# A change to a kernel

A Trainium2 kernel in raw Bass. Each change is traced through the code before it is run; then its result is given, and at the end why.

## The inputs

The reference program's inputs, by name, type and shape:

~~~text
x: float32 [4096, 128]
adj: float32 [4096, 4096]
L0_gnn_W_proj: float32 [128, 128]
L0_gnn_b_proj: float32 [128]
L0_gnn_W_gcn: float32 [128, 128]
L0_gnn_b_gcn: float32 [128]
L0_ffn_Wg: float32 [8, 128]
L0_ffn_bg: float32 [8]
L0_ffn_W1: float32 [8, 512, 128]
L0_ffn_b1: float32 [8, 512]
L0_ffn_W2: float32 [8, 128, 512]
L0_ffn_b2: float32 [8, 128]
~~~

## The kernel

This version passes the check below. Parts that the changes do not touch are left out, as marked.

~~~python
import numpy as np
import concourse.bass as bass
from concourse import mybir
from contextlib import ExitStack
P = 128
# ... lines 6 to 13 stand in the diff
    ALU, ACT, AX = mybir.AluOpType, mybir.ActivationFunctionType, mybir.AxisListType
    N, D = x.shape
    C = N // P
    TOPK = 350
    EPS = 1e-5
    E, H = b2.shape[0], w1.shape[2]
    HB = H // P
    NB = N // IW
    NK = C // CK
    NBUF = 4
    R = 4
    SEG = P // R
    STEPS = 15
    SUB = IW // P
# ... lines 28 to 36 stand in the diff
    AT_ADD, AT_NORM, AT_TURN, AT_COPY, AT_GATE = 2, 4, 4, 6, 6
# ... lines 38 to 43 left out
    NOWHERE = 1 << 20
    xs = nc.dram_tensor("routed_rows", (E * RS + TS, ROW), fp32).ap()
    ys = nc.dram_tensor("expert_rows", (2 * N, D), fp32).ap()
    ctx = ExitStack()
    with ctx:
        ctx.enter_context(nc.allow_low_precision(reason="counts of at most 128 are exact"))
        def sb(name, shape, dt=fp32):
            return ctx.enter_context(nc.sbuf_tensor(name, shape, dt))
        def sem(name):
            return ctx.enter_context(nc.semaphore(name))
        xres = sb("xres", [P, C, D])
        g_sb = sb("g_sb", [P, C, D])
# ... lines 56 to 62 stand in the diff
        aug = sb("aug", [P, 2, 2, SUB, ROW])
        xnt = sb("xnt", [P, IW])
        t_flat = tbuf[:, :, :, :].rearrange("p a b c -> p (a b c)")
        HC = C // 2
        xnorm = [w.bitcast(fp32).rearrange("p (c d) -> p c d", d=D)
                 for w in (w2h[:, :, :, :].rearrange("p e b d -> p (e b d)"),
                           w2l[:, :, :, :].rearrange("p e b d -> p (e b d)"))]
        xnorm_t = feat_t
# ... lines 71 to 91 stand in the diff
        bg_sb = sb("bg_sb", [P, 1])
# ... lines 93 to 101 stand in the diff
        stats = sb("stats", [P, C, 6])
        mean = sb("mean", [P, C])
        var = sb("var", [P, C])
        rstd = sb("rstd", [P, C])
# ... lines 106 to 147 left out
        p1 = sb("p1", [P, SUB])
        dest = sb("dest", [P, 2, C], i32)
        place = sb("place", [P, Q, E])
# ... lines 151 to 170 stand in the diff
        ps_x2, ps_xn = bank[4], bank[5]
        ps_gate = bank[6][:, 0:SUB * E]
# ... lines 173 to 175 left out
        ps_tie = bank[7][:, 8:10]
        ps_flag = bank[7][:, 16:18]
# ... lines 178 to 188 stand in the diff
        s_dve = sem("s_dve")
        s_xn1 = sem("s_xn1")
        s_tr = sem("s_tr")
# ... lines 192 to 194 left out
        s_gp = sem("s_gp")
# ... lines 196 to 216 left out
        s_spare = sem("s_spare")
# ... lines 218 to 233 left out
        class RouteSems:
            def __init__(self, v):
# ... lines 236 to 238 left out
                self.ns = sem("s_ns" + v)
# ... lines 240 to 245 stand in the diff
                self.df = sem("s_df" + v)
# ... lines 247 to 251 left out
                self.scat = [sem(f"s_scat{i}" + v) for i in range(2)]
        early, general = RoundSems("_early"), RoundSems("_general")
        routed, rerouted = RouteSems(""), RouteSems("_again")
        fixed_early = sem("s_fixed_early")
        s_padb = sem("s_padb")
        s_padd = sem("s_padd")
        s_padr = sem("s_padr")
        s_tab = sem("s_tab")
# ... lines 260 to 267 stand in the diff
        s_y = sem("s_y")
        s_yo = sem("s_yo")
        s_sc = [sem(f"s_sc{i}") for i in range(NX)]
        s_yl = [sem(f"s_yl{i}") for i in range(NK)]
        s_sum = sem("s_sum")
        s_out = sem("s_out")
        def fetch_rows(eng, f, r):
            eng.wait_ge(f.ids, r + 1)
            eng.sem_inc(s_spare, 1)
            for q in range(R):
                row = eng.value_load(ids[0:1, q:q + 1], min_val=0, max_val=N - 1)
                eng.dma_start(rowval[q * SEG:(q + 1) * SEG, :], adj_rows[bass.ds(row, 1), :]
# ... lines 280 to 286 stand in the diff
            eng.sem_inc(s_spare, 1)
            return eng.value_load(redo_i[0:1, 0:1], min_val=0, max_val=N)
        def read_rounds(eng):
            eng.wait_ge(s_nr, 1)
            eng.sem_inc(s_spare, 1)
# ... lines 292 to 314 left out
        def _(sp):
# ... lines 316 to 318 left out
            for n in range(NCH):
                if n >= NBUF:
                    sp.wait_ge(s_sq, n - NBUF + 1)
# ... lines 322 to 329 stand in the diff
                sp.dma_start(xres[:, :, :], x.rearrange("(c p) d -> p c d", p=P)).then_inc(s_xre, 16)
# ... lines 331 to 336 left out
                for i in range(2):
                    sp.wait_ge(rerouted.scat[i], NB // 2 * Q * 16)
# ... lines 339 to 376 stand in the diff
                                 ys[k * N + g * IW:k * N + (g + 1) * IW, :].rearrange("(c p) d -> p c d", p=P)
                                 ).then_inc(s_yl[g], 16)
            sp.wait_ge(s_out, NK * 16)
        @block.gpsimd
        def _(pool):
            links = [0]
            def link(ins):
                links[0] += 1
                ins.then_inc(s_pool, 1)
                pool.wait_ge(s_pool, links[0])
# ... lines 387 to 392 stand in the diff
            for i in range(2):
# ... lines 394 to 400 stand in the diff
            link(pool.affine_select(out=same_row[:, :].rearrange("p (r s) -> p r s", r=R),
                                    in_=ones_bf[:, :].rearrange("p (r s) -> p r s", r=R),
                                    compare_op=ALU.is_ge, fill=0.0, base=0, pattern=grid, channel_multiplier=1))
            link(pool.affine_select(out=same_row[:, :].rearrange("p (r s) -> p r s", r=R),
                                    in_=same_row[:, :].rearrange("p (r s) -> p r s", r=R),
                                    compare_op=ALU.is_ge, fill=0.0, base=SEG - 1, pattern=[[SEG, R], [0, SEG]],
                                    channel_multiplier=-1))
            link(pool.tensor_tensor(before_row[:, :], before[:, :], same_row[:, :], ALU.mult))
            pool.iota(rowid[:, :], [[P, C]], base=1, channel_multiplier=1)
# ... lines 410 to 424 stand in the diff
            pool.tensor_copy(base[:, :], base_i[:, :])
# ... lines 426 to 428 left out
            pool.wait_ge(s_small, 80)
            link(pool.tensor_scalar(b2_f[:, :, :], b2_f[:, :, :], WS, 0.0, ALU.mult, ALU.add))
# ... lines 431 to 457 stand in the diff
                pool.wait_ge(rs.ax, i + 1)
                for k in range(2):
                    for cc in range(SUB):
                        pool.indirect_dma_start(
                            xs, bass.IndirectOffsetOnAxis(ap=slots[:, i % 2, k * SUB + cc:k * SUB + cc + 1], axis=0),
                            aug[:, i % 2, k, cc, :], None).then_inc(rs.scat[i % 2], 16)
# ... lines 464 to 470 stand in the diff
                if i:
# ... lines 472 to 489 left out
        def _(dve):
            chain = [s_dve, 0]
            def link(ins):
                chain[1] += 1
                ins.then_inc(chain[0], 1)
                dve.wait_ge(chain[0], chain[1])
# ... lines 496 to 570 left out
            def add_features(i, b, rs, scale=False):
# ... lines 572 to 576 left out
                for cc in range(SUB):
                    last = dve.bn_stats(stats[:, b * SUB + cc, :], xres[:, b * SUB + cc, :])
                if scale:
                    link(last)
# ... lines 581 to 595 stand in the diff
                                  gate_b[:, :].rearrange("p (o e) -> p o e", o=1).to_broadcast([P, SUB, E]), ALU.add
# ... lines 597 to 603 left out
            def choose_second(i, b, rs):
                first_of_max(masked[:, :, :], m2, oh[:, SUB:Q, :]).then_inc(rs.oh, 1)
                dve.tensor_tensor(ex[:, :], m2[:, :], m1[:, :], ALU.subtract).then_inc(rs.df, 1)
            def probabilities(i, b, rs):
                q = i % 2
                for k in range(2):
                    dve.tensor_copy(aug[:, q, k, :, D].bitcast(i32), dest[:, k, b * SUB:(b + 1) * SUB])
# ... lines 611 to 617 stand in the diff
                q = i % 2
# ... lines 619 to 622 left out
                if i >= 2:
                    dve.wait_ge(rs.scat[q], i // 2 * Q * 16)
                dve.tensor_reduce(slots[:, q, :], place[:, :, :], AX.X, ALU.add)
                dve.tensor_tensor(base[:, :], base[:, :], ps_total, ALU.add).then_inc(rs.sl, 1)
                dve.wait_ge(rs.sl, i + 1)
            def counts_out(ib):
                dve.wait_ge(s_pe, (ib + 1) * NK)
                dve.tensor_copy(count[:, ib * SUB:(ib + 1) * SUB], ps_cnt[ib % 2][:, 0:SUB]).then_inc(s_cnt, 1)
            def mark_positive(n):
# ... lines 632 to 635 left out
                dve.tensor_scalar(mark, abuf[:, n % NBUF, :, :].bitcast(i32), 1.0, None, ALU.min).then_inc(s_raw, 1)
                dve.wait_ge(s_raw, n + 1)
# ... lines 638 to 646 stand in the diff
                if n == FIX:
                    dve.wait_ge(s_const, 1)
# ... lines 649 to 651 left out
                    dve.tensor_tensor(key0[:, :], key0[:, :], rowidf[:, 0:SUB], ALU.mult).then_inc(s_key0, 1)
# ... lines 653 to 670 left out
                for i, b in enumerate(ORDER):
                    if n == START[i] + AT_ADD:
# ... lines 673 to 678 stand in the diff
                        choose_second(i, b, routed)
# ... lines 680 to 687 left out
            dve.tensor_reduce(flagged[:, 1:2], flags[:, 0:SUB], AX.X, ALU.add).then_inc(s_flagged, 1)
# ... lines 689 to 693 left out
            with dve.If(redo > 0):
# ... lines 695 to 717 left out
                dve.wait_ge(s_xre, 16)
# ... lines 719 to 724 stand in the diff
                    assign(b, rerouted)
                chain[:] = before_if
            dve.tensor_copy(pad_i[:, :], base[0:1, :]).then_inc(s_padr, 1)
            first = dve.tensor_tensor(tiles[:, :], base[0:1, :], base_i[0:1, :], ALU.subtract)
            link(first)
# ... lines 730 to 738 stand in the diff
            link(dve.tensor_tensor(jump, past,
                                   skip[:, :].rearrange("p (o e) -> p o e", o=1).to_broadcast(TT), ALU.mult))
            link(dve.tensor_reduce(tile_r[:, :], jump, AX.X, ALU.add))
# ... lines 742 to 769 stand in the diff
                link(dve.tensor_tensor(xb, xb, yin[:, g, 0, :, :], ALU.add))
                dve.tensor_tensor(xb, xb, yin[:, g, 1, :, :], ALU.add).then_inc(s_sum, 1)
        @block.scalar
        def _(act):
# ... lines 774 to 810 left out
            def features_out(f, r):
                act.wait_ge(f.fmm, r + 1)
                act.activation(fixrow[0:R, :], ps_fixrow, ACT.Copy).then_inc(f.frow, 1)
            def relu_rows(f, r):
                act.wait_ge(f.ft, r + 1)
                act.activation(fixed[:, :], ps_fixt[:, 0:R], ACT.Relu, bias=bg_sb[:, 0:1]).then_inc(f.fix, 1)
            def copy_norm(i, rs):
                q = i % 2
                act.wait_ge(rs.r2, i + 1)
# ... lines 820 to 827 stand in the diff
                act.activation(ex[:, :], ex[:, :], ACT.Exp).then_inc(rs.ex, 1)
            def feat_out(ib):
                act.wait_ge(s_pe, (ib + 1) * NK)
                act.activation(feat_t[:, ib * IW:(ib + 1) * IW], ps_feat[ib % 2][:, :], ACT.Relu,
                               bias=bg_sb[:, 0:1]).then_inc(s_ev, 1)
# ... lines 833 to 858 left out
            with act.If(redo > 0):
# ... lines 860 to 863 left out
                    relu_rows(general, r)
# ... lines 865 to 899 stand in the diff
            with act.Fori(1, NT // NX) as g:
                ffn_tiles(g, False)
            y_out(NT - 1, NX - 1, (NX - 1) % 2)
            for g in range(NK):
                act.wait_ge(s_sum, g + 1)
                act.dma_start(out[g * IW:(g + 1) * IW, :].rearrange("(c p) d -> p c d", p=P),
                              xres[:, g * CK:(g + 1) * CK, :]).then_inc(s_out, 16)
        @block.tensor
        def _(pe):
            def transposes(src, dst, done):
                for cc in range(CK):
                    last = pe.transpose(dst[:, cc * P:(cc + 1) * P], src(cc), ident[:, :])
                last.then_inc(done, 1)
            pe.wait_ge(s_ident, 1)
            pe.wait_ge(s_w, 64)
            for g in range(NK + 2):
# ... lines 916 to 926 left out
                if g >= 2:
# ... lines 928 to 930 left out
                    for cc in range(CK):
                        last = pe.matmul(ps_feat[g % 2][:, cc * P:(cc + 1) * P],
                                         h2t[:, g % 2, cc * P:(cc + 1) * P], wg_sb[:, :], start=True, stop=True)
# ... lines 934 to 939 stand in the diff
                pe.matmul(ps_ncand, same_row[:, :], ncand[:, :], start=True, stop=True).then_inc(f.tot, 1)
# ... lines 941 to 945 left out
            def turn_rows(f, r):
                pe.wait_ge(f.keep, r + 1)
                pe.transpose(ps_rowt, rowgt[:, :], ident[:, :]).then_inc(f.rt, 1)
            def row_features(f, r, cs=range(C)):
# ... lines 950 to 952 left out
                if cs[-1] == C - 1:
                    last.then_inc(f.fmm, 1)
            def turn_features(f, r):
                pe.wait_ge(f.frow, r + 1)
                pe.transpose(ps_fixt, fixrow[:, :], ident[:, :]).then_inc(f.ft, 1)
# ... lines 958 to 961 left out
            def normal_transpose(i, rs):
# ... lines 963 to 969 stand in the diff
                    pe.wait_ge(rs.sl, i)
                for cc in range(SUB):
                    dst = ps_gate[:, cc * E:(cc + 1) * E]
                    last = pe.matmul(dst, xnt[:, cc * P:(cc + 1) * P], gate_w[:, :], start=True, stop=True)
                last.then_inc(rs.r3, 1)
# ... lines 975 to 985 left out
            for n in range(END):
                if n < NCH:
# ... lines 988 to 997 left out
                    for s in range(SUB):
                        last = pe.matmul(ps_cnt[ib % 2][:, s:s + 1], ind[:, buf, 0, s * P:(s + 1) * P],
# ... lines 1000 to 1005 stand in the diff
                    total_ties(early, 0)
# ... lines 1007 to 1031 left out
            with pe.If(redo > 0):
# ... lines 1033 to 1041 left out
                for b in range(NB):
                    features_back(b, b, rerouted)
# ... lines 1044 to 1098 stand in the diff
def kernel(**inputs):
# ... lines 1100 to 1103 left out
    N = adj.shape[0]
    C = N // P
    w1, w2, b1 = a["L0_ffn_W1"], a["L0_ffn_W2"], a["L0_ffn_b1"]
    E, H, D = w1.shape
# ... lines 1108 to 1129 left out
~~~

## The check

Each version is built for the chip and then run in the instruction-level simulator with its race detector on. The run must end, and the outputs must be finite and agree with the reference within bounds. A version can fail by a data race, a semaphore race, a deadlock, NaN or inf, wrong values, a read of memory that it has not written, or a refusal by the build. The simulator fills memory that was never written with NaN and refuses most reads of bytes that still belong to an earlier tile. The race detector takes semaphore waits and drains, with what follows from them, as order. Queue order serves between TensorE's matmuls and transposes, except in the row-tile case below; on another engine it does not order a compute instruction's write after an earlier compute instruction's read, whatever the distance. It also counts as data races, when nothing orders them, two engines on one PSUM bank and 32-partition quadrant, reads included; two matmuls from different row tiles of one tiling mode into one bank and quadrant; and two Pool instructions in which different Q7 cores both read or both write the same 16 partitions, the cores being counted from each operand's start partition. A wait on an engine's compute instruction covers its earlier compute instructions. Most reads of SBUF or PSUM bytes last written under another tensor's name are refused, padding included.

## Change 1, to the kernel above

~~~diff
--- before.py
+++ after.py
@@ -6,8 +6,9 @@
 IW = 512
 CK = 4
 WS = 128.0
+WX = 16.0
 ROW = 130
-TS = 256
+TS = 128
 def gnn_moe_layer(nc, x, adj_tiles, adj_rows, w_proj, b_proj, w_gcn, b_gcn,
                   w_gate, b_gate, w1, b1, w2, b2, out):
     fp32, bf16, fp16, i32 = mybir.dt.float32, mybir.dt.bfloat16, mybir.dt.float16, mybir.dt.int32
@@ -28,9 +29,14 @@
     PIECES = [(0, C // 2), (C // 2, C)]
     Q = 2 * SUB
     RS = N + TS
-    NT = 2 * N // TS + E
-    NX = 8
+    NH = 2 * N // TS + E
+    NT = NH // 2
+    NX = 6
     AHEAD = 2
+    NHA = NH + 2 * AHEAD
+    PW = 512
+    NPC = E * H // PW
+    WAT = [1 + i for i in range(2 * NPC)]
     NCH = NB * NK
     ORDER = list(range(1, NB // 2 + 1)) + [0] + list(range(NB // 2 + 1, NB))
     START = [19, 27, 35, 43, 49, 55, 60, 67]
@@ -56,7 +62,7 @@
         feat_t = sb("feat_t", [P, N])
         w1h, w1l = sb("w1h", [P, E, H], fp16), sb("w1l", [P, E, H], fp16)
         w2h, w2l = sb("w2h", [P, E, HB, D], fp16), sb("w2l", [P, E, HB, D], fp16)
-        wstage = sb("wstage", [P, E * H // 2])
+        wstage = sb("wstage", [P, 4, PW])
         abuf = sb("abuf", [P, NBUF, CK, IW])
         tbuf = sb("tbuf", [P, NBUF, CK, IW])
         ind = sb("ind", [P, NBUF, CK, IW], bf16)
@@ -71,21 +77,22 @@
         h2t = aug[:, :, :, :, :].rearrange("p a b c d -> p (a b c d)")[:, 0:2 * IW].rearrange("p (a i) -> p a i", a=2)
         a_flat = abuf[:, :, :, :].rearrange("p a b c -> p (a b c)")
         xld = a_flat[:, 0:NX * 2 * ROW].rearrange("p (n s w) -> p n s w", n=NX, s=2)
-        ysb = a_flat[:, 2560:2560 + NX * TS].rearrange("p (n s d) -> p n s d", n=NX, s=2)
-        relu = t_flat[:, 0:2 * HB * TS].rearrange("p (q h s) -> p q h s", q=2, h=HB)
+        ysb = a_flat[:, 2560:2560 + NX * 2 * TS].rearrange("p (n s d) -> p n s d", n=NX, s=2)
         yin = t_flat.rearrange("p (g k c d) -> p g k c d", g=NK, k=2, d=D)
-        t_half = t_flat[:, 2 * HB * TS:].bitcast(fp16)
-        hh = t_half[:, 0:2 * HB * TS].rearrange("p (q h s) -> p q h s", q=2, h=HB)
-        hl = t_half[:, 2 * HB * TS:4 * HB * TS].rearrange("p (q h s) -> p q h s", q=2, h=HB)
-        xh = t_half[:, 4 * HB * TS:4 * HB * TS + 2 * TS].rearrange("p (q s) -> p q s", q=2)
-        xl = t_half[:, 4 * HB * TS + 2 * TS:4 * HB * TS + 4 * TS].rearrange("p (q s) -> p q s", q=2)
+        t_half = t_flat[:, 5632:8192].bitcast(fp16)
+        hh = t_half[:, 0:4 * HB * TS].rearrange("p (q h s) -> p q h s", q=2, h=HB)
+        hl = t_half[:, 4 * HB * TS:8 * HB * TS].rearrange("p (q h s) -> p q h s", q=2, h=HB)
+        xhl = t_half[:, 8 * HB * TS:8 * HB * TS + 8 * TS].rearrange("p (q v s) -> p q v s", q=2, v=2)
         ident = sb("ident", [P, P])
+        ident_h = sb("ident_h", [P, P], fp16)
+        fold = sb("fold", [P, P])
+        nrm = sb("nrm", [P, SUB, D])
         ones_f = sb("ones_f", [P, P])
         ones_bf = sb("ones_bf", [P, P], bf16)
         before = sb("before", [P, P], bf16)
         same_row = sb("same_row", [P, P], bf16)
         before_row = sb("before_row", [P, P], bf16)
-        ones_h = sb("ones_h", [2, P], fp16)
+        ones_h = sb("ones_h", [P, P], fp16)
         wp_sb = sb("wp_sb", [P, D])
         wg_sb = sb("wg_sb", [P, D])
         bp_sb = sb("bp_sb", [P, 1])
@@ -93,9 +100,11 @@
         gate_w = sb("gate_w", [P, E])
         gate_b = sb("gate_b", [P, E])
         b1_sb = sb("b1_sb", [P, E * HB])
-        b2_f = sb("b2_f", [2, E, D])
-        b2_h = sb("b2_h", [2, E, D], fp16)
-        b2_hl = sb("b2_hl", [2, E, D], fp16)
+        b1_f = sb("b1_f", [E * HB, P])
+        b1_h = sb("b1_h", [E * HB, 2, P], fp16)
+        b2_f = wstage[0:2, 0:2, :].rearrange("p a w -> p (a w)").rearrange("p (e d) -> p e d", e=E)
+        b2_h = wstage[0:2, 2, :].bitcast(fp16).rearrange("p (e d) -> p e d", e=E)
+        b2_hl = sb("b2_hl", [P, E, D], fp16)
         pidx = sb("pidx", [P, 1], i32)
         is_p1 = sb("is_p1", [2, 1])
         is_p0 = sb("is_p0", [2, 1])
@@ -151,20 +160,20 @@
         slots = sb("slots", [P, 2, Q], i32)
         base = sb("base", [P, E])
         base_i = sb("base_i", [P, E], i32)
-        pad = sb("pad", [P, 2, ROW])
-        tnum_i = sb("tnum_i", [1, NT + AHEAD, E], i32)
-        tnum = sb("tnum", [1, NT + AHEAD, E])
-        table = wstage[0:1, :].rearrange("o (k t e) -> o k t e", e=E, k=2)
-        past = table[:, 0, 0:NT + AHEAD, :]
-        jump = table[:, 1, 0:NT + AHEAD, :]
+        pad = sb("pad", [P, ROW])
+        tnum_i = sb("tnum_i", [1, NHA, E], i32)
+        tnum = sb("tnum", [1, NHA, E])
+        table = wstage[0:1, :, :].rearrange("o (k x) w -> o k (x w)", k=2).rearrange("o k (t e) -> o k t e", e=E)
+        past = table[:, 0, 0:NHA, :]
+        jump = table[:, 1, 0:NHA, :]
         tiles = sb("tiles", [1, E])
         tiles_i = sb("tiles_i", [1, E], i32)
         ends = sb("ends", [1, E])
         skip = sb("skip", [1, E])
-        tile_e = sb("tile_e", [1, NT + AHEAD])
-        tile_ei = sb("tile_ei", [1, NT + AHEAD], i32)
-        tile_r = sb("tile_r", [1, NT + AHEAD])
-        tile_ri = sb("tile_ri", [1, NT + AHEAD], i32)
+        tile_e = sb("tile_e", [1, NHA])
+        tile_ei = sb("tile_ei", [1, NHA], i32)
+        tile_r = sb("tile_r", [1, NHA])
+        tile_ri = sb("tile_ri", [1, NHA], i32)
         pad_i = sb("pad_i", [1, E], i32)
         bank = [ctx.enter_context(nc.psum_tensor(f"bank{i}", [P, 512], fp32)) for i in range(8)]
         ps_feat, ps_cnt = bank[0:2], bank[2:4]
@@ -178,11 +187,18 @@
         ps_rowt = bank[7][:, 128:256]
         ps_fixrow = bank[7][0:R, 256:256 + D]
         ps_fixt = bank[7][:, 384:384 + P]
+        ps_xt = [bank[4 + q][:, 0:2 * TS].bitcast(fp16) for q in range(2)]
         s_x = [sem(f"s_xpiece{i}") for i in range(len(PIECES))]
         s_w = sem("s_w")
         s_small = sem("s_small")
-        s_wst = sem("s_wst")
+        s_wst = [sem(f"s_wst{i}") for i in range(4)]
+        s_fold = sem("s_fold")
+        s_whi = sem("s_whi")
         s_split = sem("s_split")
+        s_b1t = sem("s_b1t")
+        s_b1 = sem("s_b1")
+        s_b1row = sem("s_b1row")
+        s_one = sem("s_one")
         s_const = sem("s_const")
         s_ident = sem("s_ident")
         s_pool = sem("s_pool")
@@ -240,6 +256,8 @@
                 self.xn = sem("s_xn" + v)
                 self.r2 = sem("s_r2" + v)
                 self.xt = sem("s_xt" + v)
+                self.hi = sem("s_hi" + v)
+                self.lo = sem("s_lo" + v)
                 self.ax = sem("s_ax" + v)
                 self.r3 = sem("s_r3" + v)
                 self.score = sem("s_score" + v)
@@ -260,8 +278,7 @@
         s_pads = sem("s_pads")
         s_xl = [sem(f"s_xl{i}") for i in range(NX)]
         s_xp = sem("s_xp")
-        s_xh = sem("s_xh")
-        s_xlo = sem("s_xlo")
+        s_xc = sem("s_xc")
         s_h = sem("s_h")
         s_relu = sem("s_relu")
         s_hs = sem("s_hs")
@@ -280,7 +297,7 @@
                               .rearrange("o (s f) -> s (o f)", s=SEG)).then_inc(f.rows, 16)
         def load_experts(nc, eng, g, n):
             return nc.values_load_multi_w_load_instructions(
-                tile_ei[0:1, bass.ds(g * NX, n)], engines=[eng.engine], min_val=0, max_val=E - 1,
+                tile_ei[0:1, bass.ds(g * (2 * NX), n)], engines=[eng.engine], min_val=0, max_val=E - 1,
                 skip_runtime_bounds_check_because="tile_ei is min(count, E - 1) of nonnegative counts")[1]
         def read_redo(eng):
             eng.wait_ge(s_redo, 1)
@@ -322,8 +339,7 @@
                     sp.wait_ge(s_raw, n - NBUF + 1)
                 sp.dma_start(abuf[:, n % NBUF, :, :], adj_tiles[n // NK, n % NK, :, :, :]).then_inc(s_a[n % NBUF], 16)
             sp.wait_ge(s_padb, 1)
-            sp.dma_start(xs[E * RS:E * RS + TS, :].rearrange("(s p) w -> p s w", p=P), pad[:, :, :]
-                         ).then_inc(s_padd, 16)
+            sp.dma_start(xs[E * RS:E * RS + TS, :], pad[:, :]).then_inc(s_padd, 16)
             redo = read_redo(sp)
             with sp.If(redo > 0):
                 sp.wait_ge(routed.xn, NB)
@@ -339,38 +355,31 @@
             sp.wait_ge(s_padr, 1)
             for e in range(E):
                 row = sp.value_load(pad_i[0:1, e:e + 1], min_val=0, max_val=E * RS - TS)
-                sp.dma_start(xs[bass.ds(row, TS), :].rearrange("(s p) w -> p s w", p=P), pad[:, :, :]
-                             ).then_inc(s_pads, 16)
+                sp.dma_start(xs[bass.ds(row, TS), :], pad[:, :]).then_inc(s_pads, 16)
             sp.wait_ge(s_pads, 16 * E)
             sp.wait_ge(s_padd, 16)
             for i in range(2):
                 sp.wait_ge(routed.scat[i], NB // 2 * Q * 16)
             sp.wait_ge(s_tab, 1)
-            def load_tile(t, u, first=False):
-                if not first:
-                    sp.wait_ge(s_sc[u], (t - u) // NX * 32)
-                    sp.sem_inc(s_spare, 1)
-                row = sp.value_load(tile_ri[0:1, bass.ds(t, 1)], min_val=0, max_val=E * RS)
-                sp.dma_start(xld[:, u, :, :], xs[bass.ds(row, TS), :].rearrange("(s p) w -> p s w", p=P)
-                             ).then_inc(s_xl[u], 16)
+            def load_tile(h, u):
+                for v in range(2):
+                    row = sp.value_load(tile_ri[0:1, bass.ds(h + v, 1)], min_val=0, max_val=E * RS)
+                    sp.dma_start(xld[:, u, v, :], xs[bass.ds(row, TS), :]).then_inc(s_xl[u], 16)
             for u in range(NX):
-                load_tile(u, u, first=True)
+                load_tile(2 * u, u)
             with sp.Fori(1, NT // NX) as g:
                 for u in range(NX):
                     sp.wait_ge(s_sc[u], g * 32)
                     sp.sem_inc(s_spare, 1)
-                    row = sp.value_load(tile_ri[0:1, bass.ds(g * NX + u, 1)], min_val=0, max_val=E * RS)
-                    sp.dma_start(xld[:, u, :, :], xs[bass.ds(row, TS), :].rearrange("(s p) w -> p s w", p=P)
-                                 ).then_inc(s_xl[u], 16)
+                    load_tile(g * (2 * NX) + 2 * u, u)
             for u in range(AHEAD):
                 sp.wait_ge(s_sc[u], NT // NX * 32)
-                row = sp.value_load(tile_ri[0:1, NT + u:NT + u + 1], min_val=0, max_val=E * RS)
-                sp.dma_start(xld[:, u, :, :], xs[bass.ds(row, TS), :].rearrange("(s p) w -> p s w", p=P)
-                             ).then_inc(s_xl[u], 16)
+                load_tile(NH + 2 * u, u)
             for u in range(NX):
                 sp.wait_ge(s_sc[u], NT // NX * 32)
-            sp.wait_ge(s_h, (NT + 1) * HB)
-            sp.wait_ge(s_xlo, NT + AHEAD)
+            sp.wait_ge(s_h, (NT + 1) * 2)
+            sp.wait_ge(s_hs, NT * 2)
+            sp.wait_ge(s_xc, NT + AHEAD)
             for g in range(NK):
                 for k in range(2):
                     sp.dma_start(yin[:, g, k, :, :],
@@ -387,6 +396,13 @@
             link(pool.memset(ident[:, :], 0.0))
             pool.affine_select(out=ident[:, :], in_=ident[:, :], compare_op=ALU.not_equal, fill=1.0, base=0,
                                pattern=[[-1, P]], channel_multiplier=1).then_inc(s_ident, 1)
+            pool.wait_ge(s_ident, 1)
+            link(pool.tensor_scalar(fold[:, :], ident[:, :], WX, 0.0, ALU.mult, ALU.add))
+            link(pool.affine_select(out=fold[:, :], in_=fold[:, :], compare_op=ALU.is_ge, fill=-WX, base=P - 2,
+                                    pattern=[[0, P]], channel_multiplier=-1))
+            link(pool.affine_select(out=fold[:, :], in_=fold[:, :], compare_op=ALU.not_equal, fill=0.0,
+                                    base=-2 * (P - 1), pattern=[[1, P]], channel_multiplier=1))
+            pool.tensor_copy(ident_h[:, :], ident[:, :]).then_inc(s_one, 1)
             pool.dma_start(b1_sb[:, :], b1).then_inc(s_small, 16)
             pool.dma_start(gate_w[:, :], w_gate).then_inc(s_small, 16)
             pool.dma_start(gate_b[:, :], b_gate.rearrange("(o e) -> o e", o=1).to_broadcast([P, E])).then_inc(s_small, 16)
@@ -394,7 +410,7 @@
                 pool.dma_start(b2_f[i:i + 1, :, :], b2.rearrange("(o e) d -> o e d", o=1)).then_inc(s_small, 16)
             pool.memset(ones_bf[:, :], 1.0)
             pool.memset(ones_f[:, :], 1.0)
-            link(pool.memset(ones_h[:, :], 1.0))
+            link(pool.memset(ones_h[:, :], WX))
             link(pool.affine_select(out=before[:, :], in_=ones_bf[:, :], compare_op=ALU.is_ge, fill=0.0, base=-1,
                                     pattern=[[1, P]], channel_multiplier=-1))
             grid = [[-SEG, R], [0, SEG]]
@@ -410,15 +426,15 @@
             pool.iota(dest[:, :, :], [[N, 2], [P, C]], base=0, channel_multiplier=1)
             pool.iota(eidx_i[:, :, :], [[0, SUB], [-1, E]], base=E, channel_multiplier=0)
             pool.iota(base_i[:, :], [[RS, E]], base=0, channel_multiplier=0)
-            pool.iota(tnum_i[:, :, :], [[1, NT + AHEAD], [0, E]], base=0, channel_multiplier=0)
+            pool.iota(tnum_i[:, :, :], [[1, NHA], [0, E]], base=0, channel_multiplier=0)
             link(pool.iota(pidx[:, :], [[0, 1]], base=0, channel_multiplier=1))
             for b in range(STEPS):
                 for k in range(4):
                     pool.memset(bits[:, b, k:k + 1], k << (2 * (STEPS - 1 - b)))
-            pool.memset(pad[:, :, :], 0.0)
+            pool.memset(pad[:, :], 0.0)
             pool.memset(fixrow[:, :], 0.0)
             link(pool.memset(ncand[:, :], float(P)))
-            pool.memset(pad[:, :, D:D + 1].bitcast(i32), NOWHERE).then_inc(s_padb, 1)
+            pool.memset(pad[:, D:D + 1].bitcast(i32), NOWHERE).then_inc(s_padb, 1)
             pool.wait_ge(s_padb, 1)
             pool.tensor_copy(eidx[:, :, :], eidx_i[:, :, :])
             pool.tensor_copy(rowidf[:, :], rowid[:, :])
@@ -431,27 +447,26 @@
             link(pool.tensor_copy(b2_h[:, :, :], b2_f[:, :, :]))
             link(pool.tensor_tensor(b2_f[:, :, :], b2_f[:, :, :], b2_h[:, :, :], ALU.subtract))
             link(pool.tensor_scalar(b2_f[:, :, :], b2_f[:, :, :], is_p1[:, 0:1], 0.0, ALU.mult, ALU.add))
-            link(pool.tensor_scalar(b2_hl[:, :, :], b2_h[:, :, :], is_p0[:, 0:1], 0.0, ALU.mult, ALU.add))
-            pool.tensor_tensor(b2_hl[:, :, :], b2_hl[:, :, :], b2_f[:, :, :], ALU.add).then_inc(s_const, 1)
-            def split_weights():
-                halves = 0
-                for src, hi, lo in ((w1.rearrange("p e h -> p (e h)"), w1h[:, :, :].rearrange("p e h -> p (e h)"),
-                                     w1l[:, :, :].rearrange("p e h -> p (e h)")),
-                                    (w2.rearrange("p e b d -> p (e b d)"),
-                                     w2h[:, :, :, :].rearrange("p e b d -> p (e b d)"),
-                                     w2l[:, :, :, :].rearrange("p e b d -> p (e b d)"))):
-                    for half in range(2):
-                        cols = slice(half * E * H // 2, (half + 1) * E * H // 2)
-                        if halves:
-                            pool.wait_ge(s_split, halves)
-                        pool.dma_start(wstage[:, :], src[:, cols]).then_inc(s_wst, 16)
-                        halves += 1
-                        if halves == 3:
-                            pool.wait_ge(s_tr, NK)
-                        pool.wait_ge(s_wst, halves * 16)
-                        link(pool.tensor_scalar(wstage[:, :], wstage[:, :], WS, 0.0, ALU.mult, ALU.add))
-                        link(pool.tensor_copy(hi[:, cols], wstage[:, :]))
-                        pool.tensor_tensor(lo[:, cols], wstage[:, :], hi[:, cols], ALU.subtract).then_inc(s_split, 1)
+            link(pool.memset(b2_hl[:, :, :], 0.0))
+            link(pool.tensor_scalar(b2_hl[0:2, :, :], b2_h[:, :, :], is_p0[:, 0:1], 0.0, ALU.mult, ALU.add))
+            pool.tensor_tensor(b2_hl[0:2, :, :], b2_hl[0:2, :, :], b2_f[:, :, :], ALU.add).then_inc(s_const, 1)
+            w_in = [w1.rearrange("p e h -> p (e h)"), w2.rearrange("p e b d -> p (e b d)")]
+            def load_weights(i):
+                if i >= 4:
+                    pool.wait_ge(s_split, i - 3)
+                pool.dma_start(wstage[:, i % 4, :], w_in[i // NPC][:, i % NPC * PW:(i % NPC + 1) * PW]
+                               ).then_inc(s_wst[i % 4], 16)
+            def unit_column():
+                pool.wait_ge(s_gp, NK)
+                row = aug[:, :, :, :, 0:D].bitcast(fp16)
+                pool.memset(row[:, :, :, :, 2 * D - 1:2 * D], 0.0)
+                pool.memset(row[:, :, :, :, D - 1:D], 1.0).then_inc(s_one, 1)
+            def bias_row():
+                pool.wait_ge(s_b1, 2)
+                pool.wait_ge(s_split, NPC)
+                for v, dst in enumerate((w1h, w1l)):
+                    pool.dma_start(dst[P - 1:P, :, :].rearrange("o e (b p) -> o (e b) p", p=P),
+                                   b1_h[:, v, :].rearrange("r (o p) -> r o p", o=1)).then_inc(s_b1row, 16)
             def scatter(i, rs):
                 pool.wait_ge(rs.sl, i + 1)
                 pool.wait_ge(rs.meta, i + 1)
@@ -464,7 +479,13 @@
             def scale(i, b, rs):
                 pool.wait_ge(rs.st, i + 1)
                 norm_scale(pool, link, b * SUB, SUB).then_inc(rs.ns, 1)
-            split_weights()
+            pool.wait_ge(s_const, 1)
+            for i in range(2 * NPC):
+                load_weights(i)
+                if i == 0:
+                    unit_column()
+                if i == NPC + 4:
+                    bias_row()
             for i, b in enumerate(ORDER):
                 if i < NB - 1:
                     scale(i, b, routed)
@@ -581,15 +602,27 @@
                     last = norm_scale(dve, link, b * SUB, SUB)
                 last.then_inc(rs.ns if scale else rs.st, 1)
             def normalise(i, b, rs):
+                dve.wait_ge(rs.ns, i + 1)
+                if i:
+                    dve.wait_ge(rs.r2, i)
+                    dve.wait_ge(rs.lo, i)
+                for cc in range(SUB):
+                    c = b * SUB + cc
+                    last = dve.tensor_scalar(nrm[:, cc, :], xres[:, c, :], mean[:, c:c + 1],
+                                             rstd[:, c:c + 1], ALU.subtract, ALU.mult)
+                last.then_inc(rs.xn, 1)
+            def cut_rows(i, rs):
                 q = i % 2
-                dve.wait_ge(rs.ns, i + 1)
                 if i >= 2:
                     dve.wait_ge(rs.scat[q], i // 2 * Q * 16)
-                for cc in range(SUB):
-                    c = b * SUB + cc
-                    last = dve.tensor_scalar(aug[:, q, 0, cc, 0:D], xres[:, c, :], mean[:, c:c + 1],
-                                             rstd[:, c:c + 1], ALU.subtract, ALU.mult)
-                last.then_inc(rs.xn, 1)
+                if i == 0:
+                    dve.wait_ge(s_one, 2)
+                dve.wait_ge(rs.xn, i + 1)
+                row = aug[:, q, 0, :, 0:D].bitcast(fp16)
+                dve.tensor_copy(row[:, :, 0:D - 1], nrm[:, :, 0:D - 1]).then_inc(rs.hi, 1)
+                dve.wait_ge(rs.hi, i + 1)
+                dve.tensor_tensor(row[:, :, D:2 * D - 1], nrm[:, :, 0:D - 1], row[:, :, 0:D - 1], ALU.subtract
+                                  ).then_inc(rs.lo, 1)
             def choose(i, b, rs):
                 dve.wait_ge(rs.r3, i + 1)
                 dve.tensor_tensor(scores[:, :, :], ps_gate.rearrange("p (c e) -> p c e", e=E),
@@ -611,7 +644,7 @@
                 dve.wait_ge(rs.ex, i + 1)
                 link(dve.tensor_scalar(p1[:, :], ex[:, :], 1.0, None, ALU.add))
                 link(dve.reciprocal(p1[:, :], p1[:, :]))
-                link(dve.tensor_scalar(p1[:, :], p1[:, :], 1.0 / WS, None, ALU.mult))
+                link(dve.tensor_scalar(p1[:, :], p1[:, :], 1.0 / (WS * WX), None, ALU.mult))
                 dve.tensor_copy(aug[:, q, 0, :, D + 1], p1[:, :])
                 dve.tensor_tensor(aug[:, q, 1, :, D + 1], ex[:, :], p1[:, :], ALU.mult).then_inc(rs.meta, 1)
             def assign(i, rs):
@@ -638,9 +671,37 @@
                 dve.tensor_tensor(mark[:, 0:2, :], mark[:, 0:2, :], mark[:, 2:4, :], ALU.add).then_inc(s_half, 1)
                 dve.wait_ge(s_half, n + 1)
                 dve.tensor_tensor(mark[:, 0, :], mark[:, 0, :], mark[:, 1, :], ALU.add).then_inc(s_ind, 1)
+            def split_piece(i):
+                j = i % NPC
+                hi = [w1h[:, j, :], w2h[:, j, :, :].rearrange("p b d -> p (b d)")][i // NPC]
+                lo = [w1l[:, j, :], w2l[:, j, :, :].rearrange("p b d -> p (b d)")][i // NPC]
+                if i < NPC:
+                    dve.wait_ge(s_fold, i + 1)
+                    dve.tensor_copy(hi, bank[4 + i % 2][:, :]).then_inc(s_whi, 1)
+                    dve.wait_ge(s_whi, i + 1)
+                    dve.tensor_tensor(lo, bank[4 + i % 2][:, :], hi, ALU.subtract).then_inc(s_split, 1)
+                else:
+                    dve.wait_ge(s_wst[i % 4], (i // 4 + 1) * 16)
+                    src = wstage[:, i % 4, :]
+                    if i == NPC:
+                        dve.wait_ge(s_tr, NK)
+                    dve.tensor_scalar(hi, src, WS, None, ALU.mult).then_inc(s_whi, 1)
+                    dve.wait_ge(s_whi, i + 1)
+                    dve.scalar_tensor_tensor(lo, src, WS, hi, ALU.mult, ALU.subtract).then_inc(s_split, 1)
+            def split_bias():
+                dve.wait_ge(s_b1t, 1)
+                link(dve.tensor_scalar(b1_f[:, :], bank[7][0:E * HB, 0:P], WX, None, ALU.mult))
+                dve.tensor_copy(b1_h[:, 0, :], b1_f[:, :]).then_inc(s_b1, 1)
+                dve.wait_ge(s_b1, 1)
+                dve.tensor_tensor(b1_h[:, 1, :], b1_f[:, :], b1_h[:, 0, :], ALU.subtract).then_inc(s_b1, 1)
             for n in range(END):
                 if n < NCH:
                     mark_positive(n)
+                for i in range(2 * NPC):
+                    if n == WAT[i]:
+                        split_piece(i)
+                if n == 2:
+                    split_bias()
                 if n >= NK and n % NK == OUT:
                     if n // NK <= NB:
                         counts_out(n // NK - 1)
@@ -673,6 +734,7 @@
                         add_features(i, b, routed, scale=(i == NB - 1))
                     if n == START[i] + AT_NORM:
                         normalise(i, b, routed)
+                        cut_rows(i, routed)
                     if n == START[i] + AT_CHOOSE:
                         choose(i, b, routed)
                     if n == START[i] + AT_SECOND:
@@ -719,6 +781,7 @@
                 for b in range(NB):
                     add_features(b, b, rerouted, scale=True)
                     normalise(b, b, rerouted)
+                    cut_rows(b, rerouted)
                     choose(b, b, rerouted)
                     choose_second(b, b, rerouted)
                     probabilities(b, b, rerouted)
@@ -730,9 +793,8 @@
             link(dve.tensor_scalar(tiles_i[:, :], tiles[:, :], 1.0 / TS, 0.5 - 0.5 / TS, ALU.mult, ALU.add))
             link(dve.tensor_copy(tiles[:, :], tiles_i[:, :]))
             link(dve.tensor_tensor_scan(ends[:, :], ones_f[0:1, 0:E], tiles[:, :], 0.0, ALU.mult, ALU.add))
-            dve.wait_ge(s_split, 4)
             link(dve.tensor_scalar(skip[:, :], tiles[:, :], -float(TS), float(RS), ALU.mult, ALU.add))
-            TT = [1, NT + AHEAD, E]
+            TT = [1, NHA, E]
             link(dve.tensor_tensor(past, tnum[:, :, :],
                                    ends[:, :].rearrange("p (o e) -> p o e", o=1).to_broadcast(TT), ALU.is_ge))
             link(dve.tensor_reduce(tile_e[:, :], past, AX.X, ALU.add))
@@ -742,28 +804,27 @@
             link(dve.scalar_tensor_tensor(tile_r[:, :], tnum[:, :, 0], float(TS), tile_r[:, :], ALU.mult, ALU.add))
             dve.tensor_scalar(tile_ei[:, :], tile_e[:, :], float(E - 1), None, ALU.min)
             dve.tensor_scalar(tile_ri[:, :], tile_r[:, :], float(E * RS), None, ALU.min).then_inc(s_tab, 1)
-            def cut_x(t, q, fresh=False):
-                dve.wait_ge(s_xh, t + 1)
-                dve.tensor_tensor(xl[:, q, :], bank[4 + q][:, 0:TS], xh[:, q, :], ALU.subtract).then_inc(s_xlo, 1)
-            def cut_h(t, q, fresh=False):
+            def copy_x(t, q, fresh=False):
+                dve.wait_ge(s_xp, t + 1)
                 if not fresh:
-                    dve.wait_ge(s_y, t - 1)
+                    dve.wait_ge(s_h, (t - 1) * 2)
+                dve.tensor_copy(xhl[:, q, :, :].rearrange("p v s -> p (v s)"), ps_xt[q]).then_inc(s_xc, 1)
+            def cut_h(t, q):
                 for half in range(2):
-                    hb = slice(half * HB // 2, (half + 1) * HB // 2)
-                    dve.wait_ge(s_relu, t * HB + (half + 1) * HB // 2)
-                    dve.tensor_copy(hh[:, q, hb, :], relu[:, q, hb, :]).then_inc(s_hs, 1)
-                    dve.wait_ge(s_hs, t * 4 + half * 2 + 1)
-                    dve.tensor_tensor(hl[:, q, hb, :], relu[:, q, hb, :], hh[:, q, hb, :], ALU.subtract
-                                      ).then_inc(s_hs, 1)
-            cut_x(0, 0)
-            cut_x(1, 1)
+                    hb = slice(half * 2, half * 2 + 2)
+                    dve.wait_ge(s_relu, t * 2 + half + 1)
+                    dve.scalar_tensor_tensor(hl[:, q, hb, :].rearrange("p h s -> p (h s)"), bank[2 * q + half][:, :],
+                                             0.0, hh[:, q, hb, :].rearrange("p h s -> p (h s)"),
+                                             ALU.max, ALU.subtract).then_inc(s_hs, 1)
+            copy_x(0, 0, fresh=True)
+            copy_x(1, 1, fresh=True)
             for t in range(2):
-                cut_h(t, t, fresh=True)
-                cut_x(t + 2, t)
+                cut_h(t, t)
+                copy_x(t + 2, t)
             with dve.Fori(1, NT // 2) as g:
                 for u in range(2):
                     cut_h(g * 2 + u, u)
-                    cut_x(g * 2 + u + 2, u)
+                    copy_x(g * 2 + u + 2, u)
             for g in range(NK):
                 xb = xres[:, g * CK:(g + 1) * CK, :]
                 dve.wait_ge(s_yl[g], 32)
@@ -820,8 +881,7 @@
                 if i:
                     act.wait_ge(rs.r3, i)
                 act.activation(xnt[:, :], ps_xn[:, :], ACT.Copy).then_inc(rs.xt, 1)
-                if i >= 2:
-                    act.wait_ge(rs.scat[q], i // 2 * Q * 16)
+                act.wait_ge(rs.lo, i + 1)
                 act.activation(aug[:, q, 1, :, 0:D], aug[:, q, 0, :, 0:D], ACT.Copy).then_inc(rs.ax, 1)
             def exp_diff(i, rs):
                 act.wait_ge(rs.df, i + 1)
@@ -865,35 +925,23 @@
                 for b in range(NB):
                     copy_norm(b, rerouted)
                     exp_diff(b, rerouted)
-            def upper_x(t, q, fresh=False):
-                act.wait_ge(s_xp, t + 1)
+            def relu_h(t, q, fresh=False):
                 if not fresh:
-                    act.wait_ge(s_h, (t - 1) * HB)
-                act.activation(xh[:, q, :], bank[4 + q][:, 0:TS], ACT.Copy).then_inc(s_xh, 1)
-            def relu_h(t, q, e, fresh=False):
-                if not fresh:
-                    act.wait_ge(s_hs, (t - 1) * 4)
-                for hb in range(HB):
-                    if hb % 2 == 0:
-                        act.wait_ge(s_h, t * HB + hb + 2)
-                    act.activation(relu[:, q, hb, :], bank[2 * q + hb // 2][:, hb % 2 * TS:(hb % 2 + 1) * TS],
-                                   ACT.Relu, bias=b1_sb[:, bass.ds(e * HB + hb, 1)], scale=1.0 / WS
-                                   ).then_inc(s_relu, 1)
+                    act.wait_ge(s_y, t - 1)
+                for half in range(2):
+                    act.wait_ge(s_h, t * 2 + half + 1)
+                    act.activation(hh[:, q, half * 2:half * 2 + 2, :].rearrange("p h s -> p (h s)"),
+                                   bank[2 * q + half][:, :], ACT.Relu).then_inc(s_relu, 1)
             def y_out(t, u, q):
                 act.wait_ge(s_y, t + 1)
                 for s in range(2):
                     last = act.activation(ysb[:, u, s, :], bank[6 + q][:, s * D:(s + 1) * D], ACT.Copy,
                                           scale=xld[:, u, s, D + 1:D + 2])
                 last.then_inc(s_yo, 1)
-            act.wait_ge(s_tab, 1)
-            upper_x(0, 0, fresh=True)
-            upper_x(1, 1, fresh=True)
             def ffn_tiles(g, first):
-                experts = load_experts(nc, act, g, NX)
                 for u in range(NX):
                     t = g * NX + u
-                    relu_h(t, u % 2, experts[u], fresh=first and u < 2)
-                    upper_x(t + 2, u % 2)
+                    relu_h(t, u % 2, fresh=first and u < 2)
                     if not (first and u == 0):
                         y_out(t - 1, (u - 1) % NX, (u - 1) % 2)
             ffn_tiles(0, True)
@@ -934,6 +982,7 @@
                     last.then_inc(s_gp, 1)
             pe.wait_ge(s_g, NK)
             pe.wait_ge(s_const, 1)
+            pe.wait_ge(s_one, 1)
             TOTS = STEPS + 1
             def total_candidates(f, r, b):
                 pe.wait_ge(f.part, r * TOTS + b + 1)
@@ -963,7 +1012,7 @@
                 pe.wait_ge(rs.xn, i + 1)
                 if i:
                     pe.wait_ge(rs.xt, i)
-                transposes(lambda cc: aug[:, i % 2, 0, cc, 0:D], ps_xn, rs.r2)
+                transposes(lambda cc: nrm[:, cc, :], ps_xn, rs.r2)
             def gate(i, rs):
                 pe.wait_ge(rs.xt, i + 1)
                 if i:
@@ -1000,6 +1049,16 @@
                                          ones_bf[:, 0:1], start=(k == 0 and s == 0), stop=(k == NK - 1),
                                          skip_group_check=True)
                     last.then_inc(s_pe, 1)
+                if n == 1:
+                    pe.wait_ge(s_small, 80)
+                    pe.transpose(bank[7][0:E * HB, 0:P], b1_sb[:, :], ident[:, :]).then_inc(s_b1t, 1)
+                for i in range(NPC):
+                    if n == WAT[i] - 1:
+                        pe.wait_ge(s_wst[i % 4], (i // 4 + 1) * 16)
+                        if i >= 2:
+                            pe.wait_ge(s_split, i - 1)
+                        pe.matmul(bank[4 + i % 2][:, :], fold[:, :], wstage[:, i % 4, :], start=True, stop=True
+                                  ).then_inc(s_fold, 1)
                 if STEP0 <= n + 1 < TIE:
                     total_candidates(early, 0, n + 1 - STEP0)
                 if n + 1 == TIE:
@@ -1044,55 +1103,62 @@
                     normal_transpose(b, rerouted)
                     gate(b, rerouted)
                     places(b, rerouted)
-            pe.wait_ge(s_split, 4)
+            pe.wait_ge(s_split, 2 * NPC)
+            pe.wait_ge(s_b1row, 32)
             pe.wait_ge(s_tab, 1)
             def turn_x(t, u, fresh=False, round_=0):
-                pe.wait_ge(s_xl[u], round_ * 16 + 16)
+                pe.wait_ge(s_xl[u], round_ * 32 + 32)
                 if not fresh:
-                    pe.wait_ge(s_xlo, t - 1)
-                for s in range(2):
-                    last = pe.transpose(bank[4 + u % 2][:, s * P:(s + 1) * P], xld[:, u, s, 0:D], ident[:, :])
+                    pe.wait_ge(s_xc, t - 1)
+                for v in range(2):
+                    for s in range(2):
+                        last = pe.transpose(ps_xt[u % 2][:, (v * 2 + s) * P:(v * 2 + s + 1) * P],
+                                            xld[:, u, s, 0:D].bitcast(fp16)[:, v * D:(v + 1) * D], ident_h[:, :])
                 last.then_inc(s_xp, 1)
-            def layer1(t, q, e, fresh=False):
-                pe.wait_ge(s_xlo, t + 1)
+            def layer1(t, q, es, fresh=False):
+                pe.wait_ge(s_xc, t + 1)
                 for hb in range(HB):
                     if not fresh and hb % 2 == 0:
-                        pe.wait_ge(s_relu, (t - 2) * HB + hb + 2)
-                    dst = bank[2 * q + hb // 2][:, hb % 2 * TS:(hb % 2 + 1) * TS]
-                    hi = w1h[:, bass.ds(e, 1), hb * P:(hb + 1) * P].rearrange("p o h -> p (o h)")
-                    lo = w1l[:, bass.ds(e, 1), hb * P:(hb + 1) * P].rearrange("p o h -> p (o h)")
-                    pe.matmul(dst, hi, xh[:, q, :], start=True, stop=False)
-                    pe.matmul(dst, hi, xl[:, q, :], start=False, stop=False)
-                    pe.matmul(dst, lo, xh[:, q, :], start=False, stop=True).then_inc(s_h, 1)
-            def layer2(t, q, e, fresh=False):
+                        pe.wait_ge(s_hs, (t - 2) * 2 + hb // 2 + 1)
+                    for s, e in enumerate(es):
+                        dst = bank[2 * q + hb // 2][:, hb % 2 * 2 * TS + s * TS:hb % 2 * 2 * TS + (s + 1) * TS]
+                        hi = w1h[:, bass.ds(e, 1), hb * P:(hb + 1) * P].rearrange("p o h -> p (o h)")
+                        lo = w1l[:, bass.ds(e, 1), hb * P:(hb + 1) * P].rearrange("p o h -> p (o h)")
+                        xh, xl = xhl[:, q, 0, s * TS:(s + 1) * TS], xhl[:, q, 1, s * TS:(s + 1) * TS]
+                        pe.matmul(dst, hi, xh, start=True, stop=False)
+                        pe.matmul(dst, hi, xl, start=False, stop=False)
+                        last = pe.matmul(dst, lo, xh, start=False, stop=True)
+                    if hb % 2:
+                        last.then_inc(s_h, 1)
+            def layer2(t, q, es, fresh=False):
                 if not fresh:
                     pe.wait_ge(s_yo, t - 1)
+                for s, e in enumerate(es):
+                    pe.matmul(bank[6 + q][:, s * D:(s + 1) * D], ones_h[:, :],
+                              b2_hl[:, bass.ds(e, 1), :].rearrange("p o d -> p (o d)"),
+                              start=(s == 0), stop=False, skip_group_check=True)
                 for hb in range(HB):
                     if hb % 2 == 0:
-                        pe.wait_ge(s_hs, t * 4 + hb + 2)
-                    hi = w2h[:, bass.ds(e, 1), hb, :].rearrange("p o d -> p (o d)")
-                    lo = w2l[:, bass.ds(e, 1), hb, :].rearrange("p o d -> p (o d)")
-                    for s in range(2):
+                        pe.wait_ge(s_hs, t * 2 + hb // 2 + 1)
+                    for s, e in enumerate(es):
+                        hi = w2h[:, bass.ds(e, 1), hb, :].rearrange("p o d -> p (o d)")
+                        lo = w2l[:, bass.ds(e, 1), hb, :].rearrange("p o d -> p (o d)")
                         dst = bank[6 + q][:, s * D:(s + 1) * D]
                         hs, ls = hh[:, q, hb, s * P:(s + 1) * P], hl[:, q, hb, s * P:(s + 1) * P]
-                        pe.matmul(dst, hs, hi, start=(hb == 0 and s == 0), stop=False, skip_group_check=True)
+                        pe.matmul(dst, hs, hi, start=False, stop=False, skip_group_check=True)
                         pe.matmul(dst, hs, lo, start=False, stop=False, skip_group_check=True)
-                        pe.matmul(dst, ls, hi, start=False, stop=False, skip_group_check=True)
-                for s in range(2):
-                    last = pe.matmul(bank[6 + q][:, s * D:(s + 1) * D], ones_h[:, :],
-                                     b2_hl[:, bass.ds(e, 1), :].rearrange("p o d -> p (o d)"),
-                                     start=False, stop=True, skip_group_check=True)
+                        last = pe.matmul(dst, ls, hi, start=False, stop=(hb == HB - 1), skip_group_check=True)
                 last.then_inc(s_y, 1)
             turn_x(0, 0, fresh=True)
             turn_x(1, 1, fresh=True)
-            layer1(0, 0, pe.value_load(tile_ei[0:1, 0:1], min_val=0, max_val=E - 1), fresh=True)
+            layer1(0, 0, load_experts(nc, pe, 0, 2), fresh=True)
             def ffn_tiles(g, first):
-                experts = load_experts(nc, pe, g, NX + 1)
+                es = load_experts(nc, pe, g, 2 * NX + 2)
                 for u in range(NX):
                     t = g * NX + u
                     turn_x(t + 2, (u + 2) % NX, round_=g + (u + 2) // NX)
-                    layer1(t + 1, (u + 1) % 2, experts[u + 1], fresh=first and u < 1)
-                    layer2(t, u % 2, experts[u], fresh=first and u < 2)
+                    layer1(t + 1, (u + 1) % 2, es[2 * u + 2:2 * u + 4], fresh=first and u < 1)
+                    layer2(t, u % 2, es[2 * u:2 * u + 2], fresh=first and u < 2)
             ffn_tiles(0, True)
             with pe.Fori(1, NT // NX) as g:
                 ffn_tiles(g, False)
~~~

### Trace

1. Hunks in order.
 - Constants: `WX = 16`, `TS = 128`. `NH`, `NT`, `NX = 6`, `NHA`, `PW`, `NPC`, `WAT` are new or altered.
 - SBUF: `wstage` is [P, 4, 512]. `ysb`, `hh`, `hl`, `xhl` are re-laid. `ident_h`, `fold`, `nrm`, `b1_f`, `b1_h` are new. `ones_h` and `b2_hl` grow to P rows. `b2_f`, `b2_h` and `table` lie in `wstage`.
 - PSUM: `ps_xt` on banks 4 and 5, b1 on bank 7, fold outputs on banks 4 and 5.
 - Semaphores: `s_wst[4]`, `s_fold`, `s_whi`, `s_b1t`, `s_b1`, `s_b1row`, `s_one`, `rs.hi`, `rs.lo`, `s_xc`.
 - SP: one-part pads, two loads per tile.
 - Pool: fold matrix, b2, weight loads, `unit_column`, `bias_row`.
 - DVE: `nrm`, `cut_rows`, `split_piece`, `split_bias`, `copy_x`, `cut_h`.
 - ACT: `copy_norm` waits on `rs.lo`; `relu_h` takes a whole bank.
 - PE: b1 transpose, fold matmuls, fp16 transposes, both layers with an expert per half tile.

2. Numbers. `START` has 8 entries, so NB = 8, N = 4096, C = 32, NK = 8. `split_piece` takes one expert per piece, so H = 512 and HB = 4; `b2_f` of 1024 columns with D = 128 gives E = 8. Then NH = 64 + 8 = 72, NT = 36, NT // NX = 6, NHA = 76, NPC = 8. `table` gives 128 entries per half, at least 76.

3. Space per partition. Removed: `b2_f` 4096, `b2_h` 2048, half of `pad` 520. Added: `ident_h` 256, `fold` 512, `nrm` 2048, `b1_f` 512, `b1_h` 512, the two `tnum` arrays 2176, the tile rows 544. The net is −104 bytes. `xhl` ends at 4096 + 1024 = 5120 fp16, exactly the 2560 words. `ysb` ends at 2560 + 1536 = 4096, inside `abuf`.

4. Does the fold compute the right product? Rows p < 127 of `fold` hold 16 on the diagonal. Row 127 is −16, except 0 at column 127. The product is 16(w[m] − w[127]), and 0 for m = 127. A normalised row sums to zero, so x[127] is minus the sum of the others and the layer is equal. Lane 127 carries 1.0 in the high part and 0 in the low part, and row 127 of `w1h` and `w1l` carries 16·b1. Closed.

5. Scales. Layer 1 gives 16h, w2 carries 128, b2 gives 16·128, and p1 is divided by 2048. `aug[:, q, 1, :, D + 1]` is `ex` times the scaled p1. Closed.

6. `wstage`. b2 uses slots 0 to 2, and Pool waits `s_const` before load 0. Load 4 waits `s_split` ≥ 1. Piece 0's split waited `s_fold` ≥ 1, so PE has read slot 0. Load 12 waits 9, the split of piece 8 by DVE. Load 15 waits 12. Slot 0 counts 16, 32, 48, 64, each load issued after the previous was consumed, so no wait is met by two increments. The removed `dve.wait_ge(s_split, 4)` guarded the table's bytes. DVE now makes the last reads itself, and its `link` waits on later instructions cover them.

7. Can the preparation stall? PE at n issues fold n and for n ≥ 2 waits `s_split` ≥ n−1, which DVE reaches at loop index n−1. DVE at n+1 needs fold n. Load n needs split n−4. `split_bias` at n = 2 needs `s_b1t` from PE at n = 1, whose `s_small` 80 is five DMAs. `bias_row` at i = 12 needs `s_split` 8 and `s_b1` 2. None is circular.

8. Banks 4, 5 and 7. Bank 4+i%2 is rewritten only after the split of piece i−2. The first write follows `s_g` ≥ NK. `normal_transpose` at 23 waits `rs.xn`, a DVE instruction after split 7. Bank 7 is read by DVE at n = 2; the value of STEP0 is left out, so the distance to the early fix cannot be formed.

9. w2h overlays `xnorm`. Piece 8 waits `s_tr` ≥ NK, as the Pool code did at its third half. Closed.

10. `aug`. `unit_column` waits `s_gp` ≥ NK, after PE read `h2t`. `cut_rows(0)` waits `s_one` ≥ 2. For i ≥ 2 DVE waits `scat[q]`, and ACT inherits that through `rs.lo`. `nrm` is rewritten after `rs.r2` ≥ i (PE) and `rs.lo` ≥ i (DVE's own reads). For rerouted i = 0 no such wait exists. `probabilities(7)` waited `rs.ex` ≥ 8, and ACT issued that exponential after its waits on `r2` and `lo`. Closed.

11. ACT copies packed fp16 pairs as fp32. Can a pattern be NaN? That needs fp16 exponent 31 in the high half, which normalised values never have. Tiny high halves make fp32 subnormals. The Trainium skill's activation-table page reports tested results matching its steps bitwise, subnormals included; even a flush would lose only low-part terms. It closes within tolerance rather than exactly.

12. Is `bias_row`'s DMA legal? The destination is [1, 32, 128] on partition 127, the source [32, 1, 128] over 32 partitions. Element count, order and last run agree, and each SBUF side takes partitions from dim 0. The Trainium skill does not say whether differing outer shapes are accepted by the builder. This stays a risk. PE waits `s_b1row` ≥ 32 before any use.

13. Tile table. Count 1 gives 0.504 → 1, 128 gives 1.496 → 1, 129 gives 1.504 → 2. A last tile reaches at most 127 rows past the count, and the pad covers 128. The largest pad base is 7·4224 + 4096 = 33664 = E·RS − TS. Expert loads at g = 5 read 60 to 73, under 76.

14. Tile loads. Slot 0 gets 1 + 5 + 1 = 7 rounds, 224. PE at g = 5, u = 4 waits 6·32 + 32 = 224. Reload g waits `s_sc[u]` ≥ 32g, after the scatter that followed every use. NX is even, so bank parity matches.

15. FFN order. `layer1(t)` waits `s_hs` for tile t−2's half; DVE waited `s_relu` there, so ACT and DVE are off that bank. ACT rewrites `hh` after `s_y` ≥ t−1. DVE rewrites `hl` after `s_relu`. `copy_x(t)` waits `s_h` ≥ 2(t−1), so tile t−2's layer 1 is done. At t = 35: `layer1(36)` waits `s_xc` ≥ 37, `copy_x(36)`, issued after `cut_h(34)`. Final counts: `s_h` 74, `s_hs` 72, `s_xc` 38, all as SP waits.

16. Written bits. Each layer 1 group finishes before the next start in its bank. In layer 2 only s = 0 of the b2 matmul starts; s = 1 finds clear bits and overwrites, then both add. This is the PSUM page's first idiom, with disjoint columns. `ones_h` and `b2_hl` are full height and written, b2_hl's rows from 2 on by memset.

17. Operands. The fp16 transposes write fp16 in 128-element runs, aligned and even. DVE takes one PSUM input in `cut_h` and in the split. fp16 output goes to SBUF. fp32 fold matmuls fill one bank of 512 columns.

18. Weighing. No fault is established. The open points are the DMA shapes of step 12 and the unseen STEP0. The riskiest new access is the overwrite of `nrm`, closed by `dve.wait_ge(rs.r2, i)` with `dve.wait_ge(rs.lo, i)`. The forecast is that the version passes.

Verdict before the run: it passes the check (chance of passing: 77 in 100).

### Result

The version passed the check. It also gave the right result on a Trainium2 chip.

## Why change 1 passed

A near version failed with a semaphore race:

~~~text
SemaphoreRace: PE (I-5727) waits for semaphore $104 s_wst >= 16, which can be met by Pool (I-1100) (incremented it to 16) and also by Pool (I-1106) (incremented it to 64): on hardware the wait may pass after either.
~~~

From that version to this one:

~~~diff
--- before.py
+++ after.py
@@ -192,5 +192,5 @@
         s_w = sem("s_w")
         s_small = sem("s_small")
-        s_wst = sem("s_wst")
+        s_wst = [sem(f"s_wst{i}") for i in range(4)]
         s_fold = sem("s_fold")
         s_whi = sem("s_whi")
@@ -456,5 +456,5 @@
                     pool.wait_ge(s_split, i - 3)
                 pool.dma_start(wstage[:, i % 4, :], w_in[i // NPC][:, i % NPC * PW:(i % NPC + 1) * PW]
-                               ).then_inc(s_wst, 16)
+                               ).then_inc(s_wst[i % 4], 16)
             def unit_column():
                 pool.wait_ge(s_gp, NK)
@@ -682,5 +682,5 @@
                     dve.tensor_tensor(lo, bank[4 + i % 2][:, :], hi, ALU.subtract).then_inc(s_split, 1)
                 else:
-                    dve.wait_ge(s_wst, (i + 1) * 16)
+                    dve.wait_ge(s_wst[i % 4], (i // 4 + 1) * 16)
                     src = wstage[:, i % 4, :]
                     if i == NPC:
@@ -1055,5 +1055,5 @@
                 for i in range(NPC):
                     if n == WAT[i] - 1:
-                        pe.wait_ge(s_wst, (i + 1) * 16)
+                        pe.wait_ge(s_wst[i % 4], (i // 4 + 1) * 16)
                         if i >= 2:
                             pe.wait_ge(s_split, i - 1)
~~~

The weakest place is the run of weight loads. `load_weights` waits only `if i >= 4`, so loads 0 to 3 can all be in flight together.

The near version counted them on one `s_wst`. Its message says the PE wait for 16 can be met by Pool I-1100, which brought the count to 16, and also by Pool I-1106, which brought it to 64. I-1106 is likely load 3. PE could then have folded slot 0 before load 0 had landed. The DMA page gives the rule: a DMA's 16 increments come from engines that finish independently, so in-flight DMAs sharing a semaphore can fill each other's count, and each in-flight slot needs its own.

This version has `.then_inc(s_wst[i % 4], 16)`, and both readers wait for `(i // 4 + 1) * 16` on that slot. Within a slot, load i waits `s_split` ≥ i − 3, the split of piece i − 4. For pieces 0 to 7 that split follows `s_fold`, from the matmul behind PE's slot wait. For pieces 8 to 15 DVE waits on the slot itself. Each slot therefore has one load in flight, with counts 16, 32, 48 and 64, and each value has one source.

The trace in hindsight. The forecast was right. Step 6 decided it: "each load issued after the previous was consumed", counted per slot. Step 18 names the `nrm` overwrite as riskiest; the near run failed on the weight loads instead.

Step 11 is false in "even a flush would lose only low-part terms". `row[:, :, 0:D - 1]` packs two neighbouring high parts into each of the first 63 words (word 63 pairs the last one with the 1.0), so a tiny odd element makes the word subnormal while its lower half holds a full-size high part. What answers the doubt is the chip result, together with the activation-table page, whose tests include subnormals.

Step 12 left the `b1_h` DMA shapes open; the build took them and the outputs agree. Step 8 rested on STEP0, which is left out; the run shows no conflict on bank 7.

To carry over. When a staging buffer is cut into slots whose DMAs may be in flight together, check that each slot has its own completion semaphore and that each reload of a slot is ordered behind the wait on its previous load or behind that load's completion.
